# Kernel-feature memory attention and a shared-plus-routed top-two expert layer

A Trainium2 kernel in raw Bass, and a series of changes to it. Each change is traced through the code, then its result is given.

The kernel runs four stages, `memory`, `dispatch`, `routed` and `finish`, each handing every engine its own ordered list of work. `memory` leaves the attention output of 32 tiles in `y_all`; `dispatch` takes them in eight groups of four, applies SiLU, projects, adds the input, normalises, picks two experts per token and scatters the rows into the DRAM tensor `table`, while the shared expert runs as `up`, `relu`, `square` and `down` through PSUM. `routed` loads tiles of `table`, applies the chosen expert and scatters results into `pick_dram`, and `finish` sums the shared and routed parts in PSUM and normalises. Engines are ordered by semaphores that count up as groups, tiles, parts of them or transfers complete, and by `wait_ge` on those counts; small rings such as `x1T` (three slots) and `shid` (two) are reused once a reader's count has passed.

## The inputs

The reference program's inputs, by name, type and shape:

~~~text
L0_attn_x: float32 [4, 1024, 128]
L0_attn_W_in: float32 [128, 416]
L0_attn_conv_k: float32 [4, 1, 160]
L0_attn_theta: float32 [1, 1, 32, 4, 8]
L0_attn_decay_slopes: float32 [28]
L0_attn_anchor_slopes: float32 [4]
L0_attn_score_scale: float32 [32]
L0_attn_W_re: float32 [4, 4]
L0_attn_W_im: float32 [4, 4]
L0_attn_norm_scale: float32 [8]
L0_attn_W_out: float32 [128, 128]
L0_ffn_router_w: float32 [8, 128]
L0_ffn_w_fc: float32 [8, 512, 128]
L0_ffn_w_proj: float32 [8, 128, 512]
L0_ffn_shared_fc: float32 [512, 128]
L0_ffn_shared_proj: float32 [128, 512]
~~~

## The kernel

This version passes the check below. Parts that the changes do not touch are left out, as marked.

~~~python
from collections import namedtuple
from contextlib import ExitStack
import concourse.bass as bass
from concourse import mybir
ALU = mybir.AluOpType
ACT = mybir.ActivationFunctionType
AX = mybir.AxisListType
F32 = mybir.dt.float32
F32R = mybir.dt.float32r
I32 = mybir.dt.int32
U32 = mybir.dt.uint32
P = 128
D = 128
B, L = 4, 1024
TPB = L // P
NT = B * TPB
K, H, M, KQ = 32, 4, 8, 4
REP = K // KQ
KH = K * H
HM = H * M
NF = KH * M
TAPS = 4
HALO = TAPS - 1
E, FF = 8, 512
FC = FF // P
NE = E + 1
GT = 4
BLANK = 4
KG = 64
GK = KH // KG
U = 4
NG = NT // GT
NTOK = B * L
SG = NG // 2
NCONST = 22 + GK * M + KG + TAPS * KH
ROWS = 256
FULL = -(-(2 * NTOK - E * (ROWS - 1)) // ROWS)
HALF = (2 * NTOK - FULL * ROWS + E * (P - 1)) // P
TILES = FULL + HALF
REGION = NTOK
TABLE = E * REGION + E * ROWS
RW = D + 2
XR = 3
NOWHERE = 1 << 20
ROUND = 12582912.0
TURN = 6.283185
HALF_PI = 1.5707963267948966
EPS = 1e-5
WARMING = 5
ROOT_SEED = 0x5F375A00
POWERS = (0, 1, 2, 4, 6)
STEPS = 3
MemoryStage = namedtuple("MemoryStage", "sync background scalar gpsimd tensor vector y_done y_last frac_done k_kept q_kept "
                         "prod_done later_in x_tok_in table_set fills")
DispatchStage = namedtuple("DispatchStage", "sync scalar gpsimd tensor vector sent tabled experts_in")
RoutedStage = namedtuple("RoutedStage", "sync scalar gpsimd tensor vector scattered x_kept rel_done banks kept")
FinishStage = namedtuple("FinishStage", "sync scalar gpsimd tensor vector")
def build(nc, x, x_T, w_mem, w_query, consts, dist, tabs, W_out, router_T, w_up, w_down, out):
    with ExitStack() as c:
        def sb(name, shape, dt=F32):
            return c.enter_context(nc.sbuf_tensor(name, shape, dt))
# ... lines 62 to 74 left out
        table = nc.dram_tensor("table_scratch", (TABLE, RW), F32, kind="Internal").ap()
        pick_dram = nc.dram_tensor("pick_scratch", (2 * NTOK, D), F32, kind="Internal").ap()
# ... lines 77 to 99 left out
        @block.gpsimd
        def _(pool):
            tail, rest = dis.gpsimd(pool)
            mem.gpsimd(pool, tail)
# ... lines 104 to 120 left out
class Setup:
    def __init__(self, nc, c):
        def sb(name, shape, dt=F32):
            return c.enter_context(nc.sbuf_tensor("setup_" + name, shape, dt))
        QK = KQ * HM
# ... lines 126 to 137 left out
class Early:
    def __init__(self, nc, c):
        def sb(name, shape, dt=F32):
            return c.enter_context(nc.sbuf_tensor("dispatch_" + name, shape, dt))
        MOST = REGION // ROWS
# ... lines 143 to 179 left out
def memory(nc, outer, once, x_T, w_mem, w_query, consts_d, dist_d, tabs, W_out, router_T, x,
           x_tok, y_all, ident, tri, rows, w_out, routerT, table):
    with ExitStack() as c:
        def sb(name, shape, dt=F32):
            return c.enter_context(nc.sbuf_tensor("memory_" + name, shape, dt))
        def ps(name, shape):
            return c.enter_context(nc.psum_tensor("memory_" + name, shape, F32))
        def sem(name):
            return outer.enter_context(nc.semaphore("memory_" + name))
# ... lines 189 to 191 left out
        QK = KQ * HM
# ... lines 193 to 265 left out
        HL = L // 2
        FILLS = TABLE // (P * BLANK)
        FIRST_FILL = 11
        CHUNKS = ((0, 256), (256, 512), (512, 1024))
        pq_v = pq[:].rearrange("p u c -> p (u c)")
        PART = CHUNKS[0][1]
        PARTS = L // PART
        z_at = [nsum[:, n * 512:n * 512 + HALO + PART] for n in range(PARTS)]
        p_at = (nsum[:, 0:256], pq_v[:, 0:256], pq_v)
        INVERT = {4: 0, 8: 1, 12: 2, 16: 3, 20: 4, 24: 5}
# ... lines 276 to 429 left out
            def weigh(i):
                j, b = i // B, i % B
                pool.wait_ge(p_kept, 1 if j < 2 else 2 if j < 4 else 3)
                pv = p_tok[:, j, b, :].unsqueeze(2).broadcast_to([P, K, HM])
                for h in range(2):
                    pool.wait_ge(feat_done, 2 * i + 1 + h)
                    v = feat[:, i % U, h].rearrange("p (k c) -> p k c", k=K)
                    nc.gpsimd.tensor_tensor(v, v, pv, ALU.mult).then_inc(wfeat_done, 1)
# ... lines 438 to 584 left out
        def vector(dve, tail):
# ... lines 586 to 602 left out
            link(nc.vector.tensor_scalar(sp[:, 2:3], slope, -1.0, None, ALU.mult))
            nc.vector.tensor_tensor(sp[:, 0:1], slope, sp[:, 2:3], ALU.min).then_inc(soft_in, 1)
            nc.vector.tensor_scalar(theta4[:].rearrange("p g m -> p (g m)"), theta_c, 0.15915494309189535, None,
                                    ALU.mult).then_inc(th_scaled, 1)
# ... lines 607 to 631 left out
            def denominators(h):
# ... lines 633 to 636 left out
                nc.vector.tensor_tensor_scan(den[:, cols], one_row[:], pT[:, cols],
                                             den[:, HL - 1:HL] if h else 0.0, ALU.mult, ALU.add).then_inc(den_done, 1)
            def keep_den(h):
                dve.wait_ge(den_turned, h + 1)
                nc.vector.tensor_scalar(inv_den[:, 4 * h:4 * h + 4].rearrange("p j b k -> p (j b k)"), pq_v, 1e-4,
                                        None, ALU.max).then_inc(den_kept, 1)
            def invert(j):
                dve.wait_ge(den_kept, 1 + j // 4)
                v = inv_den[:, j].rearrange("p b k -> p (b k)")
                nc.vector.reciprocal(v, v).then_inc(inverted, 1)
# ... lines 647 to 655 left out
            def read_out(i, halves=(0, 1)):
# ... lines 657 to 661 left out
                for h in halves:
# ... lines 663 to 665 left out
                    nc.vector.tensor_tensor(products(i)[:, h, :].rearrange("p (q r c) -> p q r c", q=KQ, r=REP),
                                            nv, qv.unsqueeze(2).broadcast_to([P, KQ, REP, HM]), ALU.mult
                                            ).then_inc(prod_done, 1)
            def reduce(i):
                j, b = i // B, i % B
                dve.wait_ge(prod_done, 2 * i + 2)
                if b == 0 and j >= 2:
                    dve.wait_ge(y_done, j - 1)
                nc.vector.tensor_reduce(y_raw[:, j % 2, b, :], products(i)[:, 0:2].rearrange("p h (c m) -> p c h m", m=M),
                                        AX.XY, ALU.add).then_inc(red_done, 1)
            def scale_last(j):
                dve.wait_ge(red_done, GT * (j + 1))
                dve.wait_ge(inverted, j + 1)
                nc.vector.tensor_tensor(
                    y_all[:, GT * j:GT * j + GT, :].rearrange("p b (k h) -> p b k h", h=H),
                    y_raw[:, j % 2].rearrange("p b (k h) -> p b k h", h=H),
                    inv_den[:, j].unsqueeze(3).broadcast_to([P, B, K, H]), ALU.mult).then_inc(y_last, 1)
# ... lines 683 to 718 left out
        return MemoryStage(sync=sync, background=background, scalar=scalar, gpsimd=gpsimd, tensor=tensor, vector=vector,
                           y_done=y_done, y_last=y_last, frac_done=frac_done, k_kept=k_kept, q_kept=q_kept, prod_done=prod_done,
                           later_in=later_in, x_tok_in=x_tok_in, table_set=table_set, fills=FILLS)
def dispatch(nc, outer, early, mem, x_tok, y_all, ident, tri, rows, w_out, routerT, w_up, w_down, w1, w2,
             expert, start, table):
    MOST = REGION // ROWS
    LAST_REDUCES = {0: NT - 3, 1: NT - 2, 2: NT - 1}
    with ExitStack() as c:
        def sb(name, shape, dt=F32):
            return outer.enter_context(nc.sbuf_tensor("dispatch_" + name, shape, dt))
        def ps(name):
            return c.enter_context(nc.psum_tensor("dispatch_" + name, [P, GT * P], F32))
        def sem(name):
            return outer.enter_context(nc.semaphore("dispatch_" + name))
# ... lines 733 to 741 left out
        tri_r = sb("tri_r", [P, P], F32R)
        srel = sb("srel", [P, 2, GT * P])
        shid = sb("shid", [P, 2, FC, GT * P])
        pa = ps("pa")
        pb = ps("pb")
        sph = [ps(f"sph{i}") for i in range(2)]
        spo = ps("spo")
        ps("unused")
        px = ps("px")
        plr = ps("plr")
        pl, pr = plr[:, 0:GT * E], plr[:, GT * E:2 * GT * E + E]
        shared_in = sem("shared_in")
        experts_in = sem("experts_in")
        chain = sem("chain")
        ones_set = sem("ones_set")
        silu_done = sem("silu_done")
        yT_done = sem("yT_done")
# ... lines 759 to 776 left out
        up_done = sem("up_done")
        rel_done = sem("rel_done")
        hid_done = sem("hid_done")
        down_done = sem("down_done")
        added = sem("added")
        sent = [sem(f"sent{r}") for r in range(2)]
        tabled = sem("tabled")
        iota8 = rows[:, 0:E]
        token = rows[:, P:P + NT]
        def group(g):
            return slice(g * GT, (g + 1) * GT)
        def sync(sp, e):
            arrived = shared_in if e == E else experts_in
            sp.dma_start(w1[:, e], w_up[:, e]).then_inc(arrived, 16)
            sp.dma_start(w2[:, e], w_down[:, e]).then_inc(arrived, 16)
        def tensor(pe):
            def turn_y(g):
                pe.wait_ge(silu_done, g + 1)
                if g:
                    pe.wait_ge(yT_kept, g)
                else:
                    pe.wait_ge(mem.frac_done, NT)
                for t in range(GT):
                    last = nc.tensor.transpose(pa[:, t * P:(t + 1) * P], y_all[:, g * GT + t, :], ident[:])
                last.then_inc(yT_done, 1)
            def project(g):
                pe.wait_ge(yT_kept, g + 1)
                if g:
                    pe.wait_ge(var_done, g)
                else:
                    pe.wait_ge(mem.later_in, 48)
                for t in range(GT):
                    last = nc.tensor.matmul(pb[:, t * D:(t + 1) * D], syT[:, g % 2, t * P:(t + 1) * P], w_out[:],
                                            start=True, stop=True)
                last.then_inc(proj_done, 1)
            def turn_x(g):
                pe.wait_ge(x1_done, g + 1)
                if g:
                    pe.wait_ge(xT_kept, g)
                else:
                    pe.wait_ge(mem.k_kept, TPB + 1)
                for t in range(GT):
                    last = nc.tensor.transpose(px[:, t * P:(t + 1) * P], xrow[:, 0, g * GT + t, 0:D], ident[:])
                last.then_inc(xT_done, 1)
            def route(g):
                pe.wait_ge(xT_kept, g + 1)
                if g:
                    pe.wait_ge(slot_done, g)
                else:
                    pe.wait_ge(mem.q_kept, NT // 2)
                for t in range(GT):
                    last = nc.tensor.matmul(pl[:, t * E:(t + 1) * E], x1T[:, g % XR, t, :], routerT[:],
                                            start=True, stop=True)
                last.then_inc(log_done, 1)
            def rank(g):
                pe.wait_ge(sel_done, g + 1)
                pe.wait_ge(seen_done, g + 1)
                pe.wait_ge(log_kept, g + 1)
                sv = sel[:, g % 2].rearrange("p t e -> p (t e)")
                nc.tensor.matmul(pr[:, 0:GT * E], tri_r[:], sv, start=True, stop=False)
                for t in range(GT - 1):
                    nc.tensor.matmul(pr[:, (t + 1) * E:GT * E], ones_r[:],
                                     sel[:, g % 2, t:t + 1, :].broadcast_to([P, GT - 1 - t, E]), start=False, stop=False)
                nc.tensor.matmul(pr[:, 0:GT * E], ones_r[:],
                                 seen[:, g % 2].unsqueeze(1).broadcast_to([P, GT, E]), start=False, stop=True
                                 ).then_inc(rank_done, 1)
            def total():
                pe.wait_ge(seen_done, NG + 1)
                pe.wait_ge(slot_done, NG)
                nc.tensor.matmul(pr[:, GT * E:], ones_r[:], seen[:, NG % 2], start=True, stop=True).then_inc(total_done, 1)
            def up(g, q):
                n = g * FC + q
                if n >= 2:
                    pe.wait_ge(rel_done, n - 1)
                if n == 0:
                    pe.wait_ge(shared_in, 32)
                    pe.wait_ge(mem.prod_done, 2 * NT)
                nc.tensor.matmul(sph[q % 2][:], w1[:, E, q * P:(q + 1) * P],
                                 x1T[:, g % XR].rearrange("p t c -> p (t c)"), start=True, stop=True
                                 ).then_inc(up_done, 1)
            def down(g, t):
                if t == 0:
                    pe.wait_ge(hid_done, g * FC + FC)
                    if g:
                        pe.wait_ge(added, g)
                for q in range(FC):
                    last = nc.tensor.matmul(spo[:, t * D:(t + 1) * D], shid[:, g % 2, q, t * P:(t + 1) * P],
                                            w2[:, E, q, :], start=(q == 0), stop=(q == FC - 1))
                if t == GT - 1:
                    last.then_inc(down_done, 1)
            def tail(i):
                if i == NT - 4:
                    turn_y(0)
# ... lines 870 to 879 left out
            def rest():
                turn_y(2)
                up(0, 0)
                project(2)
                up(0, 1)
                turn_x(1)
                up(0, 2)
                route(1)
                up(0, 3)
                turn_y(3)
                down(0, 0)
                down(0, 1)
                rank(1)
                for g in range(1, NG):
                    if g + 1 < NG:
                        turn_x(g + 1)
                    if g + 2 < NG:
                        project(g + 2)
                    up(g, 0)
                    if g + 1 < NG:
                        route(g + 1)
                    if g > 1:
                        down(g - 1, 0)
                    up(g, 1)
                    if g > 1:
                        down(g - 1, 1)
                    if g + 1 < NG:
                        rank(g + 1)
                    else:
                        total()
                    up(g, 2)
                    down(g - 1, 2)
                    up(g, 3)
                    if g + 3 < NG:
                        turn_y(g + 3)
                    down(g - 1, 3)
                for t in range(GT):
                    down(NG - 1, t)
            return tail, rest
        def scalar(act):
            def silu(g):
                if g < TPB - 2:
                    act.wait_ge(mem.y_done, g + 1)
                else:
                    act.wait_ge(mem.y_last, g - (TPB - 2) + 1)
                v = y_all[:, group(g), :]
                nc.scalar.activation(v, v, ACT.Silu).then_inc(silu_done, 1)
            def keep_y(g):
                act.wait_ge(yT_done, g + 1)
                if g >= 2:
                    act.wait_ge(proj_done, g - 1)
                nc.scalar.copy(syT[:, g % 2], pa[:]).then_inc(yT_kept, 1)
            def second_row(g):
                act.wait_ge(x1_done, g + 1)
                nc.scalar.copy(xrow[:, 1, group(g), 0:D], xrow[:, 0, group(g), 0:D]).then_inc(row_done, 1)
            def keep_x(g):
                act.wait_ge(xT_done, g + 1)
                if g >= XR:
                    act.wait_ge(up_done, (g - XR + 1) * FC)
                nc.scalar.copy(x1T[:, g % XR].rearrange("p t c -> p (t c)"), px[:]).then_inc(xT_kept, 1)
            def slope(g):
                act.wait_ge(gap_done, g + 1)
                nc.scalar.activation(ratio[:], gap[:], ACT.Tanh, scale=0.5).then_inc(ratio_done, 1)
            def weigh(g):
                act.wait_ge(ratio_done, g + 1)
                nc.scalar.activation(xrow[:, 0, group(g), D + 1], ratio[:], ACT.Copy, scale=0.5, bias=0.5)
                nc.scalar.activation(xrow[:, 1, group(g), D + 1], ratio[:], ACT.Copy, scale=-0.5, bias=0.5
                                     ).then_inc(weight_done, 1)
            def relu(g, q):
                n = g * FC + q
                act.wait_ge(up_done, n + 1)
                if n >= 2:
                    act.wait_ge(hid_done, n - 1)
                nc.scalar.activation(srel[:, q % 2, :], sph[q % 2][:], ACT.Relu).then_inc(rel_done, 1)
            def square(g, q):
                act.wait_ge(rel_done, g * FC + q + 1)
                if g >= 2:
                    act.wait_ge(down_done, g - 1)
                nc.scalar.activation(shid[:, g % 2, q, :], srel[:, q % 2, :], ACT.Square).then_inc(hid_done, 1)
            def tail(i):
                if i in (12, 20):
                    silu(i // 8 - 1)
                if i == NT - 4:
                    keep_y(0)
                if i == NT - 3:
                    for g in range(2, NG - 2):
                        silu(g)
                    nc.scalar.copy(tri_r[:], tri[:])
                    nc.scalar.activation(ones_r[:], tri[:], ACT.Copy, bias=1.0, scale=0.0).then_inc(ones_set, 1)
                    keep_y(1)
            def rest():
                keep_x(0)
                second_row(0)
                slope(0)
                weigh(0)
                keep_y(2)
                for g in range(NG):
                    if 0 < g < NG - 1:
                        keep_x(g + 1)
                    relu(g, 0)
                    square(g, 0)
                    if 0 < g < NG - 1:
                        second_row(g + 1)
                    relu(g, 1)
                    if g == 0:
                        keep_x(1)
                    square(g, 1)
                    if g == 0:
                        second_row(1)
                    if 0 < g < NG - 1:
                        slope(g + 1)
                        weigh(g + 1)
                    relu(g, 2)
                    square(g, 2)
                    if g == 0:
                        slope(1)
                        weigh(1)
                    relu(g, 3)
                    square(g, 3)
                    if g in (2, 3):
                        silu(g + 4)
                    if g + 3 < NG:
                        keep_y(g + 3)
            return tail, rest
        def gpsimd(pool):
            def inverse_root(g):
                pool.wait_ge(var_done, g + 1)
                nc.gpsimd.tensor_tensor(root[:], var[:], minus_half[:], ALU.pow).then_inc(root_done, 1)
            def scatter(g):
                pool.wait_ge(row_done, g + 1)
                pool.wait_ge(weight_done, g + 1)
                pool.wait_ge(slot_done, g + 1)
                if g == 0:
                    pool.wait_ge(mem.table_set, 16 * mem.fills)
                for t in range(GT):
                    if t == 2 and g + 2 in POWERS:
                        inverse_root(g + 2)
                    n = g * GT + t
                    for r in range(2):
                        if g < NG - 1 and (g - 1) * FC + t + 3 > 0:
                            pool.wait_ge(hid_done if r else up_done, (g - 1) * FC + t + 3)
                        nc.gpsimd.indirect_dma_start(
                            out=table, in_=xrow[:, r, n, :], in_offset=None,
                            out_offset=bass.IndirectOffsetOnAxis(ap=slot[:, r, n:n + 1], axis=0)
                        ).then_inc(sent[r], 16)
            def tail(i):
                if i >= NT - 2:
                    inverse_root(i - (NT - 2))
            def rest():
                for g in range(NG):
                    scatter(g)
            return tail, rest
        def vector(dve):
            cnt = [0]
            def link(ins):
# ... lines 1035 to 1047 left out
            def tokens():
# ... lines 1049 to 1051 left out
                link(last)
            def residual(g):
                dve.wait_ge(proj_done, g + 1)
                if g:
                    dve.wait_ge(x1_done, g)
                else:
                    dve.wait_ge(mem.x_tok_in, 16 * B)
                link(nc.vector.tensor_tensor(res[:].rearrange("p t c -> p (t c)"), pb[:],
                                             x_tok[:, group(g), :].rearrange("p t c -> p (t c)"), ALU.add))
                for t in range(GT):
                    last = nc.vector.bn_stats(stats[:, t, :], res[:, t, :])
                link(last)
                for t in range(GT):
                    last = nc.vector.bn_aggr(mv[:, t, :], stats[:, t, :])
                link(last)
                nc.vector.tensor_scalar(var[:], mv[:, :, 1], EPS, None, ALU.add).then_inc(var_done, 1)
            def normalise(g):
                dve.wait_ge(var_done, g + 1)
                if g in POWERS:
                    dve.wait_ge(root_done, POWERS.index(g) + 1)
                else:
                    link(nc.vector.tensor_scalar(bits[:], var[:].bitcast(I32), 1, None, ALU.logical_shift_right))
                    link(nc.vector.tensor_scalar(root[:].bitcast(I32), bits[:], -1.0, float(ROOT_SEED), ALU.mult, ALU.add))
                for n in range(1 if g in POWERS else STEPS):
                    link(nc.vector.tensor_tensor(newton[:, 0], var[:], root[:], ALU.mult))
                    link(nc.vector.scalar_tensor_tensor(newton[:, 1], newton[:, 0], -0.5, root[:], ALU.mult, ALU.mult))
                    link(nc.vector.scalar_tensor_tensor(root[:], newton[:, 1], 1.5, root[:], ALU.add, ALU.mult))
                for t in range(GT):
                    last = nc.vector.tensor_scalar(xrow[:, 0, g * GT + t, 0:D], res[:, t, :], mv[:, t, 0:1],
                                                   root[:, t:t + 1], ALU.subtract, ALU.mult)
                last.then_inc(x1_done, 1)
            def choose(g):
                dve.wait_ge(log_done, g + 1)
                nc.vector.tensor_copy(lg[:].rearrange("p t e -> p (t e)"), pl).then_inc(log_kept, 1)
                dve.wait_ge(log_kept, g + 1)
                for t in range(GT):
                    last = nc.vector.max(best[:, t, :], lg[:, t, :])
                link(last)
                nc.vector.tensor_tensor(gap[:], best[:, :, 0], best[:, :, 1], ALU.subtract).then_inc(gap_done, 1)
                for t in range(GT):
                    last = nc.vector.max_index(which[:, t, :], best[:, t, :], lg[:, t, :])
                link(last)
                hv = hot[:, g % 2]
                link(nc.vector.tensor_tensor(hv, iota8.unsqueeze(1).unsqueeze(1).broadcast_to([P, 2, GT, E]),
                                             which[:, :, 0:2].rearrange("p t r -> p r t").unsqueeze(3)
                                             .broadcast_to([P, 2, GT, E]), ALU.is_equal))
                nc.vector.tensor_tensor(sel[:, g % 2], hv[:, 0], hv[:, 1], ALU.add).then_inc(sel_done, 1)
            def count(g):
                dve.wait_ge(sel_done, g + 1)
                link(nc.vector.tensor_reduce(part[:], sel[:, g % 2].bitcast(F32).rearrange("p t e -> p e t"), AX.X,
                                             ALU.add))
                nc.vector.tensor_tensor(seen[:, (g + 1) % 2], seen[:, g % 2].bitcast(F32), part[:], ALU.add
                                        ).then_inc(seen_done, 1)
            def place(g):
                dve.wait_ge(rank_done, g + 1)
                link(nc.vector.tensor_tensor(base[:], pr[:, 0:GT * E].rearrange("p (t e) -> p t e", e=E),
                                             off[:].unsqueeze(1).broadcast_to([P, GT, E]), ALU.add))
                link(nc.vector.tensor_tensor(hit[:], base[:].unsqueeze(1).broadcast_to([P, 2, GT, E]), hot[:, g % 2],
                                             ALU.mult))
                link(nc.vector.tensor_reduce(spot[:], hit[:], AX.X, ALU.add))
                nc.vector.tensor_copy(slot[:, :, group(g)], spot[:]).then_inc(slot_done, 1)
            def add_shared(g):
                dve.wait_ge(down_done, g + 1)
                nc.vector.tensor_tensor(y_all[:, group(g), :], spo[:].rearrange("p (t c) -> p t c", c=D),
                                        xrow[:, 0, group(g), 0:D], ALU.add).then_inc(added, 1)
            def table_of_tiles():
                dve.wait_ge(total_done, 1)
                n_e = pr[:, GT * E:]
                link(nc.vector.tensor_tensor(fills[:], n_e.unsqueeze(2).broadcast_to([P, E, MOST]),
                                             steps[:, 0].unsqueeze(1).broadcast_to([P, E, MOST]), ALU.is_ge))
                link(nc.vector.tensor_reduce(whole[:, 0], fills[:], AX.X, ALU.add))
                link(nc.vector.tensor_tensor_scan(whole[:, 1], one8[:], whole[:, 0], 0.0, ALU.mult, ALU.add))
                link(nc.vector.tensor_scalar(stride[:], whole[:, 0], float(-ROWS), float(REGION), ALU.mult, ALU.add))
                link(nc.vector.tensor_tensor(past[:], rows[:, 0:FULL].unsqueeze(2).broadcast_to([P, FULL, E]),
                                             whole[:, 1].unsqueeze(1).broadcast_to([P, FULL, E]), ALU.is_ge))
                link(nc.vector.tensor_reduce(owner[:], past[:], AX.X, ALU.add))
                link(nc.vector.tensor_tensor(past[:], past[:], stride[:].unsqueeze(1).broadcast_to([P, FULL, E]),
                                             ALU.mult))
                link(nc.vector.tensor_reduce(moved[:], past[:], AX.X, ALU.add))
                nc.vector.tensor_scalar(expert[:, 0:FULL], owner[0:1, :], float(E - 1), None, ALU.min)
                nc.vector.scalar_tensor_tensor(start[:, 0:FULL], rows[0:1, 0:FULL], float(ROWS), moved[0:1, :], ALU.mult,
                                               ALU.add).then_inc(tabled, 1)
# ... lines 1134 to 1169 left out
                    residual(1)
                    choose(0)
            def rest(reduce, invert, scale_last):
                place(0)
                count(0)
                normalise(1)
                for g in range(NG):
                    if g >= 2:
                        add_shared(g - 2)
                    if g + 2 < NG:
                        residual(g + 2)
                    if g + 1 < NG:
                        choose(g + 1)
                    if g + 2 < NG:
                        normalise(g + 2)
                    if g + 1 < NG:
                        place(g + 1)
                        count(g + 1)
                    else:
                        table_of_tiles()
                    if g in LAST_REDUCES:
                        reduce(LAST_REDUCES[g])
                    if g == 0:
                        invert(TPB - 2)
                        scale_last(TPB - 2)
                    elif g == 2:
                        invert(TPB - 1)
                        scale_last(TPB - 1)
                add_shared(NG - 2)
                table_of_halves()
                add_shared(NG - 1)
            return tail, rest
        return DispatchStage(sync=sync, scalar=scalar, gpsimd=gpsimd, tensor=tensor, vector=vector,
                             sent=sent, tabled=tabled, experts_in=experts_in)
def routed(nc, outer, dis, ident, w1, w2, expert, start, table, pick_dram):
    HALVES = ROWS // P
    U = 4
    XU = 8
    with ExitStack() as c:
        def sb(name, shape, dt=F32):
            return c.enter_context(nc.sbuf_tensor("routed_" + name, shape, dt))
        def ps(name, shape):
            return c.enter_context(nc.psum_tensor("routed_" + name, shape, F32))
        def sem(name):
            return outer.enter_context(nc.semaphore("routed_" + name))
# ... lines 1215 to 1249 left out
        def sync(sp):
            sp.wait_ge(dis.tabled, 1)
            def load(t, u):
# ... lines 1253 to 1255 left out
                if t == 0:
                    for r in range(2):
                        sp.wait_ge(dis.sent[r], 16 * NT)
                if not early(t, XU):
                    sp.wait_ge(scattered[u], passes(t - XU))
# ... lines 1261 to 1263 left out
            tiles(lambda: None, load)
        def gpsimd(pool):
            def body(t, u):
                pool.wait_ge(kept, t + 1)
                for h in range(height(t)):
                    nc.gpsimd.indirect_dma_start(
                        out=pick_dram, in_=ob[:, u, h, :], in_offset=None,
                        out_offset=bass.IndirectOffsetOnAxis(ap=xg[:, t % XU, h, D:D + 1].bitcast(U32), axis=0),
                        bounds_check=2 * NTOK - 1, oob_is_err=False).then_inc(scattered[u], 16)
            tiles(lambda: None, body)
        def tensor(pe):
            def turn(t, u):
# ... lines 1276 to 1280 left out
                last.then_inc(turned, 1)
            def up(t, u):
                s = u % 2
                pe.wait_ge(x_kept, t + 1)
                pe.wait_ge(w_ready, t + 1)
                n = height(t) * P
                per = FC // height(t)
                for q in range(FC):
                    if q % per == 0 and not early(t, 2):
                        pe.wait_ge(rel_done, min(parts(t - 2) + q // per + 1, parts(t - 1)))
                    last = nc.tensor.matmul(ph[s][:, q * n:(q + 1) * n], w1c[:, u, q * P:(q + 1) * P], xs[:, s, 0:n],
                                            start=True, stop=True)
                    if q % per == per - 1:
                        last.then_inc(up_done, 1)
            def down(t, u):
                s = u % 2
                pe.wait_ge(hid_done, parts(t + 1))
                n = height(t) * P
                if not early(t, 1):
                    pe.wait_ge(kept, t)
                for h in range(height(t)):
                    for q in range(FC):
                        last = nc.tensor.matmul(po[:, h * D:(h + 1) * D],
                                                hid[:, s, q * n + h * P:q * n + (h + 1) * P],
                                                w2c[:, u, q, :], start=(q == 0), stop=(q == FC - 1))
                last.then_inc(down_done, 1)
# ... lines 1307 to 1317 left out
        def scalar(act):
            def keep_x(t, u):
                act.wait_ge(turned, t + 1)
                if not early(t, 2):
                    act.wait_ge(up_done, parts(t - 1))
                n = height(t) * P
                nc.scalar.copy(xs[:, u % 2, 0:n], px[:, 0:n]).then_inc(x_kept, 1)
            def rectified(t, u):
                s = u % 2
                for n in range(parts(t), parts(t + 1)):
                    o = (n - parts(t)) * FC * P
                    act.wait_ge(up_done, n + 1)
                    if n >= 2:
                        act.wait_ge(hid_done, n - 1)
                    nc.scalar.activation(rel[:, n % 2, :], ph[s][:, o:o + FC * P], ACT.Relu).then_inc(rel_done, 1)
            def squared(t, u):
                s = u % 2
                for n in range(parts(t), parts(t + 1)):
                    o = (n - parts(t)) * FC * P
                    act.wait_ge(rel_done, n + 1)
                    if o == 0 and not early(t, 2):
                        act.wait_ge(down_done, t - 1)
                    nc.scalar.activation(hid[:, s, o:o + FC * P], rel[:, n % 2, :], ACT.Square).then_inc(hid_done, 1)
            def front():
                keep_x(0, 0)
                keep_x(1, 1)
                rectified(0, 0)
                squared(0, 0)
            def body(t, u):
                if not beyond(t, 1):
                    rectified(t + 1, (u + 1) % U)
                if not beyond(t, 2):
                    keep_x(t + 2, (u + 2) % U)
                if not beyond(t, 1):
                    squared(t + 1, (u + 1) % U)
            tiles(front, body)
# ... lines 1354 to 1382 left out
def finish(nc, outer, rou, ident, y_all, eps, warm, pick_dram, out):
    with ExitStack() as c:
        def sb(name, shape, dt=F32):
            return c.enter_context(nc.sbuf_tensor("finish_" + name, shape, dt))
        def sem(name):
            return outer.enter_context(nc.semaphore("finish_" + name))
        AS_THEY_COME = 2
        PARTS = [(g, range(GT)) for g in range(NG - 1)] + [(NG - 1, range(0, 2)), (NG - 1, range(2, GT))]
        BY_DVE = (NG,)
        BY_POOL = (3, 4, 5, 6)
        pick = sb("pick", [P, 2, NT, D])
        stats = sb("stats", [P, NG, GT, 6])
        mv = sb("mv", [P, NG, GT, 2])
        std = sb("std", [P, NG, GT])
        rstd = sb("rstd", [P, NG, GT])
        shift = sb("shift", [P, NG, GT])
        xo = sb("xo", [P, NG, GT, D])
        both = [c.enter_context(nc.psum_tensor(f"finish_both{g}", [P, GT * D], F32)) for g in range(NG)]
        picked = [sem(f"picked{g}") for g in range(NG)]
        both_done = sem("both_done")
        pooled = sem("pooled")
        stats_done = sem("stats_done")
        var_done = sem("var_done")
        std_done = sem("std_done")
        rstd_done = sem("rstd_done")
# ... lines 1408 to 1412 left out
        def bank(n):
            return both[n % NG]
        def sync(sp):
            for scattered, count in rou.scattered:
                sp.wait_ge(scattered, count)
            def load(g):
                for r in range(2):
                    sp.dma_start(pick[:, r, g * GT:(g + 1) * GT, :],
                                 pick_dram[r * NTOK:(r + 1) * NTOK, :].rearrange("(p t) d -> p t d", p=P)
                                 [:, g * GT:(g + 1) * GT, :]).then_inc(picked[g], 16)
            def store(n):
                g, ts = PARTS[n]
                if n in BY_DVE:
                    sp.wait_ge(dve_done, BY_DVE.index(n) + 1)
                else:
                    sp.wait_ge(act_done, n + 1 - sum(d < n for d in BY_DVE))
                sp.dma_start(out[ts.start:ts.stop, g * P:(g + 1) * P, :].rearrange("b p d -> p b d"),
                             xo[:, g, ts.start:ts.stop]).then_inc(stored, 16)
# ... lines 1431 to 1435 left out
        def tensor(pe):
# ... lines 1437 to 1439 left out
                                 y_all[:, g * GT + ts.start:g * GT + ts.stop, :].rearrange("p t d -> p (t d)"),
                                 start=True, stop=False)
            def picks(n):
                g, ts = PARTS[n]
                if g in BY_POOL:
                    pe.wait_ge(pooled, BY_POOL.index(g) + 1)
                else:
                    pe.wait_ge(picked[g], 32)
                last_r = 0 if g in BY_POOL else 1
                for r in range(last_r + 1):
                    last = nc.tensor.matmul(bank(n)[:, ts.start * D:ts.stop * D], ident[:],
                                            pick[:, r, g * GT + ts.start:g * GT + ts.stop, :].rearrange("p t d -> p (t d)"),
                                            start=False, stop=(r == last_r))
                last.then_inc(both_done, 1)
            shared(4)
            shared(7)
            pe.wait_ge(rou.x_kept, TILES)
# ... lines 1457 to 1467 left out
        def scalar(act):
            def root(n):
                g, ts = PARTS[n]
                act.wait_ge(var_done, n + 1)
                nc.scalar.activation(std[:, g, ts.start:ts.stop], mv[:, g, ts.start:ts.stop, 1], ACT.Sqrt, bias=eps[:]
                                     ).then_inc(std_done, 1)
            def normalise(n, ts):
                g = PARTS[n][0]
                act.wait_ge(shift_done, n + 1)
                for t in ts:
                    last = nc.scalar.activation(xo[:, g, t, :], bank(n)[:, t * D:(t + 1) * D], ACT.Identity,
                                                bias=shift[:, g, t:t + 1], scale=rstd[:, g, t:t + 1])
                if ts[-1] == PARTS[n][1][-1]:
                    last.then_inc(act_done, 1)
            act.wait_ge(eps_set, 1)
            nc.scalar.activation(warm[:], eps[:], ACT.Sqrt)
            for n in range(AS_THEY_COME):
                root(n)
                normalise(n, (0, 1, 2, 3))
            root(AS_THEY_COME)
            for n in range(AS_THEY_COME, NG - 1):
                normalise(n, (0, 1))
                root(n + 1)
                normalise(n, (2, 3))
            root(NG)
            normalise(NG - 1, (0, 1))
        def gpsimd(pool):
            for n, g in enumerate(BY_POOL):
                pool.wait_ge(picked[g], 32)
                v = slice(g * GT, (g + 1) * GT)
                nc.gpsimd.tensor_tensor(pick[:, 0, v, :], pick[:, 0, v, :], pick[:, 1, v, :], ALU.add).then_inc(pooled, 1)
        def vector(dve):
            nc.vector.memset(eps[:], EPS).then_inc(eps_set, 1)
            def measure(n):
                g, ts = PARTS[n]
# ... lines 1503 to 1509 left out
                last.then_inc(var_done, 1)
            def invert(n):
                g, ts = PARTS[n]
                v = slice(ts.start, ts.stop)
                dve.wait_ge(std_done, n + 1)
                dve.wait_ge(var_done, n + 1)
                nc.vector.reciprocal(rstd[:, g, v], std[:, g, v]).then_inc(rstd_done, 1)
                dve.wait_ge(rstd_done, n + 1)
                nc.vector.scalar_tensor_tensor(shift[:, g, v], mv[:, g, v, 0], -1.0, rstd[:, g, v], ALU.mult, ALU.mult
                                               ).then_inc(shift_done, 1)
            def normalise(n):
                g, ts = PARTS[n]
                for t in ts:
                    last = nc.vector.tensor_scalar(xo[:, g, t, :], bank(n)[:, t * D:(t + 1) * D], mv[:, g, t, 0:1],
                                                   rstd[:, g, t:t + 1], ALU.subtract, ALU.mult)
                last.then_inc(dve_done, 1)
# ... lines 1526 to 1536 left out
def kernel(**inputs):
# ... lines 1538 to 1542 left out
    def flat(name):
        return np.asarray(inputs["L0_attn_" + name], np.float32)
# ... lines 1545 to 1548 left out
    consts[:, 0] = np.tile(np.concatenate([flat("decay_slopes"), flat("anchor_slopes")]), B)
    consts[:, 1] = np.tile(flat("score_scale"), B)
    consts[:, 2:6] = np.tile(conv[:, KH:KH + K].T, (B, 1))
# ... lines 1552 to 1554 left out
    consts[:, 22:38] = np.tile(flat("theta").reshape(GK, KG, M).transpose(1, 0, 2).reshape(KG, GK * M), (2, 1))
    consts[:, 38:102] = np.tile(np.eye(KG), (2, 1))
# ... lines 1557 to 1579 left out
    args = [nc.dram_tensor(n, a.shape, mb.dt.float32, kind="ExternalInput").ap() for n, a in arrays.items()]
    out = nc.dram_tensor("out", (B, L, D), mb.dt.float32, kind="ExternalOutput").ap()
# ... lines 1582 to 1585 left out
~~~

## The check

Each version is built for the chip and then run in the instruction-level simulator with its race detector on. The run must end, and the outputs must be finite and agree with the reference within bounds. A version can fail by a data race (a PSUM bank conflict among them), a semaphore race, a deadlock, NaN or inf, wrong values, a read of memory that it has not written, or a refusal by the build. The simulator fills memory that was never written with NaN and refuses most reads of bytes that still belong to an earlier tile.

## Change 1, to the kernel above

~~~diff
--- before.py
+++ after.py
@@ -48,7 +48,7 @@
 EPS = 1e-5
 WARMING = 5
 ROOT_SEED = 0x5F375A00
-POWERS = (0, 1, 2, 4, 6)
+POWERS = (0, 1)
 STEPS = 3
 MemoryStage = namedtuple("MemoryStage", "sync background scalar gpsimd tensor vector y_done y_last frac_done k_kept q_kept "
                          "prod_done later_in x_tok_in table_set fills")
@@ -722,7 +722,8 @@
 def dispatch(nc, outer, early, mem, x_tok, y_all, ident, tri, rows, w_out, routerT, w_up, w_down, w1, w2,
              expert, start, table):
     MOST = REGION // ROWS
-    LAST_REDUCES = {0: NT - 3, 1: NT - 2, 2: NT - 1}
+    LAST_REDUCES = {2: NT - 2, 3: NT - 1}
+    LAST_BLOCKS = {1: TPB - 2, 3: TPB - 1}
     with ExitStack() as c:
         def sb(name, shape, dt=F32):
             return outer.enter_context(nc.sbuf_tensor("dispatch_" + name, shape, dt))
@@ -890,19 +891,28 @@
                 down(0, 0)
                 down(0, 1)
                 rank(1)
-                for g in range(1, NG):
-                    if g + 1 < NG:
-                        turn_x(g + 1)
+                turn_x(2)
+                project(3)
+                up(1, 0)
+                route(2)
+                up(1, 1)
+                up(1, 2)
+                down(0, 2)
+                rank(2)
+                up(1, 3)
+                turn_y(4)
+                down(0, 3)
+                for g in range(2, NG):
                     if g + 2 < NG:
                         project(g + 2)
                     up(g, 0)
                     if g + 1 < NG:
+                        turn_x(g + 1)
+                    up(g, 1)
+                    if g + 1 < NG:
                         route(g + 1)
-                    if g > 1:
-                        down(g - 1, 0)
-                    up(g, 1)
-                    if g > 1:
-                        down(g - 1, 1)
+                    down(g - 1, 0)
+                    down(g - 1, 1)
                     if g + 1 < NG:
                         rank(g + 1)
                     else:
@@ -974,9 +984,11 @@
                 weigh(0)
                 keep_y(2)
                 for g in range(NG):
-                    if 0 < g < NG - 1:
+                    if g == 1:
+                        keep_x(2)
+                    relu(g, 0)
+                    if 1 < g < NG - 1:
                         keep_x(g + 1)
-                    relu(g, 0)
                     square(g, 0)
                     if 0 < g < NG - 1:
                         second_row(g + 1)
@@ -986,18 +998,20 @@
                     square(g, 1)
                     if g == 0:
                         second_row(1)
-                    if 0 < g < NG - 1:
+                    if 1 < g < NG - 1:
                         slope(g + 1)
                         weigh(g + 1)
                     relu(g, 2)
                     square(g, 2)
-                    if g == 0:
-                        slope(1)
-                        weigh(1)
+                    if g < 2:
+                        slope(g + 1)
+                        weigh(g + 1)
+                    elif g == 4:
+                        silu(7)
                     relu(g, 3)
                     square(g, 3)
-                    if g in (2, 3):
-                        silu(g + 4)
+                    if g == 2:
+                        silu(6)
                     if g + 3 < NG:
                         keep_y(g + 3)
             return tail, rest
@@ -1016,8 +1030,7 @@
                         inverse_root(g + 2)
                     n = g * GT + t
                     for r in range(2):
-                        if g < NG - 1 and (g - 1) * FC + t + 3 > 0:
-                            pool.wait_ge(hid_done if r else up_done, (g - 1) * FC + t + 3)
+                        pool.wait_ge(hid_done if r else up_done, g * FC + t + 1)
                         nc.gpsimd.indirect_dma_start(
                             out=table, in_=xrow[:, r, n, :], in_offset=None,
                             out_offset=bass.IndirectOffsetOnAxis(ap=slot[:, r, n:n + 1], axis=0)
@@ -1173,28 +1186,27 @@
                 place(0)
                 count(0)
                 normalise(1)
-                for g in range(NG):
-                    if g >= 2:
-                        add_shared(g - 2)
+                residual(2)
+                choose(1)
+                normalise(2)
+                place(1)
+                count(1)
+                reduce(NT - 3)
+                for g in range(1, NG - 1):
+                    choose(g + 1)
                     if g + 2 < NG:
                         residual(g + 2)
-                    if g + 1 < NG:
-                        choose(g + 1)
+                    place(g + 1)
+                    count(g + 1)
                     if g + 2 < NG:
                         normalise(g + 2)
-                    if g + 1 < NG:
-                        place(g + 1)
-                        count(g + 1)
-                    else:
-                        table_of_tiles()
+                    add_shared(g - 1)
                     if g in LAST_REDUCES:
                         reduce(LAST_REDUCES[g])
-                    if g == 0:
-                        invert(TPB - 2)
-                        scale_last(TPB - 2)
-                    elif g == 2:
-                        invert(TPB - 1)
-                        scale_last(TPB - 1)
+                    if g in LAST_BLOCKS:
+                        invert(LAST_BLOCKS[g])
+                        scale_last(LAST_BLOCKS[g])
+                table_of_tiles()
                 add_shared(NG - 2)
                 table_of_halves()
                 add_shared(NG - 1)
~~~

The change cuts POWERS to two groups, reorders the dispatch work on the tensor, scalar and vector engines, and gives every scatter transfer a later wait. Two things are to be checked: whether the new orders, with silu(6) and silu(7) waiting on y_last, contain no circular wait, and whether slope(g) has read gap before choose(g + 1) overwrites it.

ACT meets `silu(6)`, which needs `y_last >= 1`, after `square(2, 3)`, and `silu(7)`, which needs 2, after `square(4, 2)`. On DVE `scale_last` ends loop trips 1 and 3, behind `add_shared(0)` and `add_shared(2)`. These need `down(0, 3)` and `down(2, 3)`, which PE issues ahead of `up(2, 0)` and `up(4, 0)`, so ahead of what ACT has already consumed. `turn_y(7)`, which needs `silu(7)`, stands behind `up(4, 3)`. In PE trip g, `project(g + 2)` and `turn_x(g + 1)` need trip g - 1 of DVE and ACT; `rank(g + 1)` needs `choose(g + 1)`, fed by the earlier `route(g + 1)`. With `POWERS = (0, 1)`, `scatter` calls no `inverse_root`, so its later waits hold up no other engine's dispatch work. Each of these waits points backwards.

`gap` is one buffer. After `slope(g)`, `weigh(g)` waits on ACT for `ratio_done >= g + 1`, so the read has ended before ACT goes on. `keep_x(g + 1)` stands later in ACT's order for every g below `NG - 1`. It raises `xT_kept` to g + 2, `route(g + 1)` waits for that, and `choose(g + 1)` waits for its `log_done`. The overwrite follows the read.

Verdict: it passes the check.

Result: the version passed the check.

## Change 2, to the kernel above

~~~diff
--- before.py
+++ after.py
@@ -47,6 +47,7 @@
 HALF_PI = 1.5707963267948966
 EPS = 1e-5
 WARMING = 5
+WARMING_TURN = 7
 ROOT_SEED = 0x5F375A00
 POWERS = (0, 1, 2, 4, 6)
 STEPS = 3
@@ -746,7 +747,7 @@
         pb = ps("pb")
         sph = [ps(f"sph{i}") for i in range(2)]
         spo = ps("spo")
-        ps("unused")
+        idle = ps("idle")
         px = ps("px")
         plr = ps("plr")
         pl, pr = plr[:, 0:GT * E], plr[:, GT * E:2 * GT * E + E]
@@ -915,6 +916,10 @@
                     down(g - 1, 3)
                 for t in range(GT):
                     down(NG - 1, t)
+                pe.wait_ge(sent[0], 16 * (NT - 2))
+                for n in range(WARMING_TURN):
+                    nc.tensor.matmul(idle[:, 0:2 * P], ident[:],
+                                     x1T[:, (NG - 2) % XR, 0:2].rearrange("p t c -> p (t c)"), start=True, stop=True)
             return tail, rest
         def scalar(act):
             def silu(g):
~~~

The change names the unused PSUM bank idle and ends the dispatch tensor work with seven matmuls into it, after a wait on sent[0]. Two things are to be checked: whether sent[0] >= 16 * (NT - 2) is a well-defined wait while several scatter transfers may be raising that semaphore, and whether idle and the x1T slot of group NG - 2 are safe to use at that point.

`scatter` covers eight groups of four tiles, and each r = 0 transfer ends in `.then_inc(sent[r], 16)`, so 32 transfers take `sent[0]` to 512; `16 * (NT - 2)` is 480. Ahead of a group's transfers Pool waits on `row_done`, `weight_done`, `slot_done` and, for group 0, `table_set`; ahead of most transfers with `g < NG - 1` it also waits on `up_done` or `hid_done`. No earlier transfer raises any of these, so many can be in flight together.

The Trainium skill's page "DMA: Bandwidth & Descriptors" states that each of the 16 engines posts its own +1 as its share lands. The count 480 can be the first thirty transfers, or 29 complete ones plus 16 increments spread over the other three. Different sets meet one wait, which is a semaphore race on `sent[0]`.

`idle` is a new name, used only by these matmuls. `(NG - 2) % XR` is slot 0, filled for group 6; group 7 uses slot 1, and PE passed `xT_kept >= 7` in `route(6)`. Neither operand depends on a scatter, so the wait protects no data; the check refuses it because it is ambiguous.

Verdict: it fails with a semaphore race.

Result: the version failed with a semaphore race.

~~~text
SemaphoreRace: PE (I-4222) waits for semaphore $187 dispatch_sent0 >= 480, which can be met by Pool (I-2596) (incremented it to 16), Pool (I-2602) (incremented it to 32), Pool (I-2611) (incremented it to 48), Pool (I-2619) (incremented it to 64), Pool (I-2630) (incremented it to 80), Pool (I-2638) (incremented it to 96), Pool (I-2646) (incremented it to 112), Pool (I-2654) (incremented it to 128), Pool (I-2665) (incremented it to 144), Pool (I-2673) (incremented it to 160), Pool (I-2683) (incremented it to 176), Pool (I-2691) (incremented it to 192), Pool (I-2702) (incremented it to 208), Pool (I-2710) (incremented it to 224), Pool (I-2718) (incremented it to 240), Pool (I-2726) (incremented it to 256), Pool (I-2737) (incremented it to 272), Pool (I-2745) (incremented it to 288), Pool (I-2755) (incremented it to 304), Pool (I-2763) (incremented it to 320), Pool (I-2774) (incremented it to 336), Pool (I-2782) (incremented it to 352), Pool (I-2790) (incremented it to 368), Pool (I-2798) (incremented it to 384), Pool (I-2809) (incremented it to 400), Pool (I-2817) (incremented it to 416), Pool (I-2825) (incremented it to 432), Pool (I-2833) (incremented it to 448), Pool (I-2843) (incremented it to 464), Pool (I-2849) (incremented it to 480) and also by Pool (I-2611) (incremented it  [cut]
~~~

## Change 3, to the kernel above

~~~diff
--- before.py
+++ after.py
@@ -47,6 +47,7 @@
 HALF_PI = 1.5707963267948966
 EPS = 1e-5
 WARMING = 5
+WARMING_TURN = 7
 ROOT_SEED = 0x5F375A00
 POWERS = (0, 1, 2, 4, 6)
 STEPS = 3
@@ -746,7 +747,7 @@
         pb = ps("pb")
         sph = [ps(f"sph{i}") for i in range(2)]
         spo = ps("spo")
-        ps("unused")
+        idle = ps("idle")
         px = ps("px")
         plr = ps("plr")
         pl, pr = plr[:, 0:GT * E], plr[:, GT * E:2 * GT * E + E]
@@ -780,6 +781,7 @@
         down_done = sem("down_done")
         added = sem("added")
         sent = [sem(f"sent{r}") for r in range(2)]
+        nearly = sem("nearly")
         tabled = sem("tabled")
         iota8 = rows[:, 0:E]
         token = rows[:, P:P + NT]
@@ -915,6 +917,10 @@
                     down(g - 1, 3)
                 for t in range(GT):
                     down(NG - 1, t)
+                pe.wait_ge(sent[0], 16 * (NT - 2))
+                for n in range(WARMING_TURN):
+                    nc.tensor.matmul(idle[:, 0:2 * P], ident[:],
+                                     x1T[:, (NG - 2) % XR, 0:2].rearrange("p t c -> p (t c)"), start=True, stop=True)
             return tail, rest
         def scalar(act):
             def silu(g):
@@ -1015,6 +1021,8 @@
                     if t == 2 and g + 2 in POWERS:
                         inverse_root(g + 2)
                     n = g * GT + t
+                    if n == NT - 2:
+                        nc.gpsimd.sem_inc(nearly, 1)
                     for r in range(2):
                         if g < NG - 1 and (g - 1) * FC + t + 3 > 0:
                             pool.wait_ge(hid_done if r else up_done, (g - 1) * FC + t + 3)
~~~

The change ends the dispatch tensor work with a wait on sent[0] and seven matmuls into the bank now named idle, and has scatter raise a new semaphore nearly. Two things are to be checked: whether sent[0] >= 16 * (NT - 2) is a well-defined wait while several scatter transfers may be raising that semaphore, and whether the sem_inc of nearly supplies any ordering the new matmuls need.

Each r = 0 transfer in `scatter` adds 16 to `sent[0]`, 32 of them in all, for a final 512. The new wait asks for `16 * (NT - 2)`, which is 480. Between transfers Pool waits only on counts such as `up_done`, `hid_done` and `slot_done`, raised by PE, ACT and DVE; in group 7 the test `g < NG - 1` is false and the eight transfers go out with no wait between them. Nothing makes one land before the next starts.

As the Trainium skill's page "DMA: Bandwidth & Descriptors" says, the 16 engines finish independently, and increments of a later transfer can fill the count of an earlier one. Thus 480 does not name thirty particular transfers: parts of the last two can stand in for parts missing elsewhere. That is a semaphore race on `sent[0]`.

`nc.gpsimd.sem_inc(nearly, 1)` runs once, at n = 30, but the name is new and PE waits on `sent[0]` instead, so the increment orders nothing. The matmuls read only `ident`, which PE's transposes have already used, and slot 0 of `x1T`, covered by `xT_kept >= 7` in `route(6)`; the wait on `sent[0]` protects neither, yet the check rejects it.

Verdict: it fails with a semaphore race.

Result: the version failed with a semaphore race.

~~~text
SemaphoreRace: PE (I-4223) waits for semaphore $187 dispatch_sent0 >= 480, which can be met by Pool (I-2596) (incremented it to 16), Pool (I-2602) (incremented it to 32), Pool (I-2611) (incremented it to 48), Pool (I-2619) (incremented it to 64), Pool (I-2630) (incremented it to 80), Pool (I-2638) (incremented it to 96), Pool (I-2646) (incremented it to 112), Pool (I-2654) (incremented it to 128), Pool (I-2665) (incremented it to 144), Pool (I-2673) (incremented it to 160), Pool (I-2683) (incremented it to 176), Pool (I-2691) (incremented it to 192), Pool (I-2702) (incremented it to 208), Pool (I-2710) (incremented it to 224), Pool (I-2718) (incremented it to 240), Pool (I-2726) (incremented it to 256), Pool (I-2737) (incremented it to 272), Pool (I-2745) (incremented it to 288), Pool (I-2755) (incremented it to 304), Pool (I-2763) (incremented it to 320), Pool (I-2774) (incremented it to 336), Pool (I-2782) (incremented it to 352), Pool (I-2790) (incremented it to 368), Pool (I-2798) (incremented it to 384), Pool (I-2809) (incremented it to 400), Pool (I-2817) (incremented it to 416), Pool (I-2825) (incremented it to 432), Pool (I-2833) (incremented it to 448), Pool (I-2843) (incremented it to 464), Pool (I-2849) (incremented it to 480) and also by Pool (I-2611) (incremented it  [cut]
~~~
